# Four chained token layers: attention blocks around a four-layer selective state-space scan

A Trainium2 kernel in Tile, and a series of changes to it. Each change is traced through the code, then its result is given.

The kernel keeps the token activations in SBUF and runs four layers in turn: cross-attention with an FFN, a self/cross/gated block, a selective-scan stack over 576 positions, and a second self/cross/MLP block. TensorE does the projections, transposes, depthwise convolution and the sum over scan states in PSUM; VectorE does the layer-norm statistics, the step-size polynomial and the scans, and ScalarE the exponentials and activations. In `layer2`, `prepare` runs `front` for block `n + 1` from inside `scan` of block `n`, through `between()`, so that the next block's convolution and projections overlap the current scan. Each tag of a pool has a fixed number of slots, a slot passes to the next tile of its tag once every access of the old tile is done, and the framework derives all semaphores from the tile accesses.

## The inputs

The reference program's inputs, by name, type and shape:

~~~text
x: float32 [4, 512, 256]
ctx_768: float32 [4, 64, 192]
L0_xattn_Wq: float32 [256, 256]
L0_xattn_bq: float32 [256]
L0_xattn_Wk: float32 [192, 256]
L0_xattn_bk: float32 [256]
L0_xattn_Wv: float32 [192, 256]
L0_xattn_bv: float32 [256]
L0_xattn_Wo: float32 [256, 256]
L0_xattn_bo: float32 [256]
L0_xattn_ln_g: float32 [256]
L0_xattn_ln_b: float32 [256]
L0_xattn_W1: float32 [256, 1024]
L0_xattn_b1: float32 [1024]
L0_xattn_W2: float32 [1024, 256]
L0_xattn_b2: float32 [256]
L1_xattn_Wq1: float32 [256, 1024]
L1_xattn_Wk1: float32 [256, 1024]
L1_xattn_Wv1: float32 [256, 1024]
L1_xattn_Wo1: float32 [1024, 256]
L1_xattn_bo1: float32 [256]
L1_xattn_Wq2: float32 [256, 1024]
L1_xattn_Wk2: float32 [192, 1024]
L1_xattn_Wv2: float32 [192, 1024]
L1_xattn_Wo2: float32 [1024, 256]
L1_xattn_bo2: float32 [256]
L1_xattn_Wp: float32 [256, 2048]
L1_xattn_bp: float32 [2048]
L1_xattn_Wf: float32 [1024, 256]
L1_xattn_bf: float32 [256]
L1_xattn_g1: float32 [256]
L1_xattn_b1: float32 [256]
L1_xattn_g2: float32 [256]
L1_xattn_b2: float32 [256]
L1_xattn_g3: float32 [256]
L1_xattn_b3: float32 [256]
L2_xattn_pre_w1: float32 [192, 256]
L2_xattn_pre_w2: float32 [256, 256]
L2_xattn_norm_w: float32 [4, 256]
L2_xattn_in_proj_w: float32 [4, 1024, 256]
L2_xattn_conv_w: float32 [4, 512, 4]
L2_xattn_conv_b: float32 [4, 512]
L2_xattn_x_proj_w: float32 [4, 48, 512]
L2_xattn_dt_proj_w: float32 [4, 512, 16]
L2_xattn_dt_proj_b: float32 [4, 512]
L2_xattn_A_log: float32 [4, 512, 16]
L2_xattn_D_param: float32 [4, 512]
L2_xattn_out_proj_w: float32 [4, 256, 512]
L2_xattn_final_norm_w: float32 [256]
L3_xattn_ln1_g: float32 [256]
L3_xattn_ln1_b: float32 [256]
L3_xattn_ln2_g: float32 [256]
L3_xattn_ln2_b: float32 [256]
L3_xattn_ln3_g: float32 [256]
L3_xattn_ln3_b: float32 [256]
L3_xattn_sa_wq: float32 [256, 256]
L3_xattn_sa_bq: float32 [256]
L3_xattn_sa_wk: float32 [256, 256]
L3_xattn_sa_bk: float32 [256]
L3_xattn_sa_wv: float32 [256, 256]
L3_xattn_sa_bv: float32 [256]
L3_xattn_sa_wo: float32 [256, 256]
L3_xattn_sa_bo: float32 [256]
L3_xattn_ca_wq: float32 [256, 256]
L3_xattn_ca_bq: float32 [256]
L3_xattn_ca_wk: float32 [256, 192]
L3_xattn_ca_bk: float32 [256]
L3_xattn_ca_wv: float32 [256, 192]
L3_xattn_ca_bv: float32 [256]
L3_xattn_ca_wo: float32 [256, 256]
L3_xattn_ca_bo: float32 [256]
L3_xattn_mlp_w1: float32 [1024, 256]
L3_xattn_mlp_b1: float32 [1024]
L3_xattn_mlp_w2: float32 [256, 1024]
L3_xattn_mlp_b2: float32 [256]
~~~

## The kernel

This version passes the check below.

~~~python
from contextlib import ExitStack
import concourse.bass as bass
import concourse.tile as tile
from concourse import mybir
from concourse.masks import make_identity
from concourse._compat import with_exitstack
F32 = mybir.dt.float32
AF = mybir.ActivationFunctionType
ALU = mybir.AluOpType
AX = mybir.AxisListType
PSUM = bass.MemoryType.PSUM
DRAM = bass.MemoryType.DRAM
P = 128
B = 4
T = 512
NT = B * T // P
TPB = T // P
D = 256
DC = D // P
S = 64
CP = 96
H = 16
FF = 1024
L = 4
E = 512
EC = E // P
NS = 16
R = 16
TS = S + T
TH = TS // 2
NR = TS // CP
EPS = 1e-5
LOG1P = [
    1.0,
    -0.4999949336051941,
    0.3331909775733948,
    -0.2484298199415207,
    0.19106006622314453,
    -0.13663244247436523,
    0.07822593301534653,
    -0.029505226761102676,
    0.005232691299170256,
]
_COLS = [
    ("l0_bq", 2), ("l0_bk", 2), ("l0_g", 2), ("l0_b", 2), ("l0_b1", 8),
    ("l1_g1", 2), ("l1_b1", 2), ("l1_g2", 2), ("l1_b2", 2), ("l1_g3", 2), ("l1_b3", 2), ("l1_bp", 16),
    ("l2_nw", 2 * L), ("l2_cb", EC * L), ("l2_dtb", EC * L), ("l2_D", EC * L), ("l2_cw", EC * L * 4),
    ("l2_A", EC * L * NS),
    ("l3_g1", 2), ("l3_b1", 2), ("l3_g2", 2), ("l3_b2", 2), ("l3_g3", 2), ("l3_b3", 2),
    ("l3_bq", 4), ("l3_bk", 4), ("l3_cbq", 2), ("l3_cbk", 2), ("l3_mb1", 8),
    ("mask", 8),
]
_COL = {}
_n = 0
for _name, _w in _COLS:
    _COL[_name] = (_n, _w)
    _n += _w
NCOL = _n
_ROWS = ["l0_bv", "l0_bo", "l0_b2", "l1_bo1", "l1_bo2", "l1_bf", "l2_fw", "l3_bv", "l3_bo", "l3_cbv", "l3_cbo", "l3_mb2"]
_ROW = {name: i for i, name in enumerate(_ROWS)}
@with_exitstack
def kernel_body(ctx: ExitStack, tc: tile.TileContext, t: dict, out: bass.AP):
    nc = tc.nc
    keep = ctx.enter_context(tc.tile_pool(name="keep", bufs=1))
    ident = keep.tile([P, P], F32, name="ident")
    make_identity(nc, ident)
    cols = keep.tile([P, NCOL], F32, name="cols")
    nc.scalar.dma_start(out=cols, in_=t["cols"])
    ctxT = keep.tile([CP, 2, B, 2, S], F32, name="ctxT")
    nc.scalar.dma_start(out=ctxT, in_=t["ctxT"].rearrange("(c p) b r s -> p c b r s", p=CP))
    mean_w = keep.tile([P, 1], F32, name="mean_w")
    nc.gpsimd.memset(mean_w, 1.0 / D)
    def col(name, i=0, n=1):
        at = _COL[name][0] + i
        return cols[:, at : at + n]
    def row(pool, name):
        r = pool.tile([P, D], F32, name=f"row_{name}")
        nc.scalar.dma_start(out=r, in_=t["rows"][_ROW[name]].partition_broadcast(P))
        return r
    def load_w(pool, name, shape, p=P, src=None, **kw):
        w = pool.tile(shape, F32, name=f"w_{name}", **kw)
        nc.sync.dma_start(out=w, in_=(t[name] if src is None else src).rearrange("(c p) n -> p c n", p=p))
        return w
    turn = [0]
    def affine(dst, src, mul=None, add=None):
        turn[0] += 1
        if turn[0] % 2:
            if mul is None and add is None:
                nc.vector.tensor_copy(dst, src)
            elif mul is None:
                nc.vector.tensor_scalar(dst, src, add, None, ALU.add)
            elif add is None:
                nc.vector.tensor_scalar(dst, src, mul, None, ALU.mult)
            else:
                nc.vector.tensor_scalar(dst, src, mul, add, ALU.mult, ALU.add)
        else:
            nc.scalar.activation(
                dst, src, AF.Identity, scale=1.0 if mul is None else mul, bias=0.0 if add is None else add
            )
    def matmul_k(dst, pairs):
        n = len(pairs)
        for i, (a, b) in enumerate(pairs):
            nc.tensor.matmul(dst, a, b, start=(i == 0), stop=(i == n - 1))
    def ln_stats(pool, src):
        mv = pool.tile([P, NT, 2], F32, name="ln_mv", tag="ln_mv")
        for i in range(NT):
            st = pool.tile([P, 6], F32, name="ln_st", tag="ln_st", bufs=4)
            nc.vector.bn_stats(out=st, in_=src[:, i, :])
            nc.vector.bn_aggr(out=mv[:, i, :], in_=st)
        rstd = pool.tile([P, NT], F32, name="ln_rstd", tag="ln_rstd")
        nc.vector.tensor_scalar(rstd, mv[:, :, 1], EPS, None, ALU.add)
        nc.scalar.activation(rstd, rstd, AF.Sqrt)
        nc.vector.reciprocal(rstd, rstd)
        return mv, rstd
    def transposed(pool, psum, src, name, g=None, bb=None):
        dst = pool.tile([P, DC, T], F32, name=name, tag=name, bufs=2)
        for c in range(DC):
            ps = psum.tile([P, T], F32, name="ps_tr", tag="pt")
            for j in range(TPB):
                nc.tensor.transpose(ps[:, j * P : (j + 1) * P], src[:, j, c * P : (c + 1) * P], ident)
            affine(dst[:, c, :], ps, None if g is None else col(g, c), None if bb is None else col(bb, c))
        return dst
    def ln_T(pool, psum, src, stats, b, g, bb):
        mv, rstd = stats
        xn = pool.tile([P, TPB, D], F32, name="xn", tag="xn")
        for j in range(TPB):
            i = b * TPB + j
            nc.vector.tensor_scalar(
                xn[:, j, :], src[:, i, :], mv[:, i, 0:1], rstd[:, i : i + 1], ALU.subtract, ALU.mult
            )
        return transposed(pool, psum, xn, "hT", g, bb)
    def out_proj(psum, AT, Wo, n, j, add, dst):
        po = psum.tile([P, T], F32, name="ps_wo", tag="o")
        matmul_k(po[:, :D], [(AT[:, c, j * P : (j + 1) * P], Wo[:, c, :]) for c in range(n)])
        nc.vector.tensor_add(dst, po[:, :D], add)
    def cross_kv(pool, psum, Wk, Wv, hd, bk=None, bv=None):
        nch = H * hd // P
        hpc = P // hd
        Kbd = pool.tile([P, nch, B, hpc, S], F32, name="Kbd")
        Vbd = pool.tile([P, B, H // 2, 2, hd], F32, name="Vbd")
        nc.gpsimd.memset(Vbd, 0.0)
        if hd == 64:
            nc.gpsimd.memset(Kbd, 0.0)
        for m in range(nch):
            ps = psum.tile([P, T], F32, name="ps_k", tag="pt")
            matmul_k(
                ps[:, : B * S],
                [(Wk[:, c, m * P : (m + 1) * P], ctxT[:, c, :, 0, :]) for c in range(2)],
            )
            psb = ps[:, : B * S].rearrange("p (b s) -> p b s", b=B)
            if hd == 64:
                for j in range(2):
                    q = slice(j * 64, (j + 1) * 64)
                    nc.vector.tensor_copy(Kbd[q, m, :, j, :], psb[q])
            else:
                kT = pool.tile([P, B, S], F32, name="kT_c", tag="kT_c", bufs=2)
                nc.vector.tensor_scalar(kT, psb, col(bk, m), None, ALU.add)
                nc.vector.tensor_mul(
                    Kbd[:, m],
                    kT.unsqueeze(2).broadcast_to([P, B, hpc, S]),
                    col("mask", 0, 8).unsqueeze(1).unsqueeze(3).broadcast_to([P, B, hpc, S]),
                )
        for b in range(B):
            ps = psum.tile([P, 2, T], F32, name="ps_v", tag="big")
            w = H * hd
            for n0 in range(0, w, T):
                n1 = min(w, n0 + T)
                matmul_k(
                    ps[:, n0 // T, : n1 - n0],
                    [(ctxT[:, c, b].rearrange("p r s -> p (r s)"), Wv[:, c, n0:n1]) for c in range(2)],
                )
            psv = ps.rearrange("p a n -> p (a n)")[:, :w].rearrange("p (h r d) -> p h r d", r=2, d=hd)
            for r in range(2):
                q = slice(r * 64, (r + 1) * 64)
                if bv is None:
                    nc.scalar.copy(Vbd[q, b, :, r, :], psv[q, :, r, :])
                else:
                    bvv = bv.rearrange("p (h r d) -> p h r d", r=2, d=hd)
                    nc.vector.tensor_add(Vbd[q, b, :, r, :], psv[q, :, r, :], bvv[q, :, r, :])
        return Kbd, Vbd
    def cross_group(pool, psum, qT, j0, b, Kbd, Vbd, hd, Wo, add, dst):
        nch = H * hd // P
        w = (P // hd) * S
        pT = pool.tile([P, H // 2, 2, P], F32, name="pT", tag="pT", bufs=2)
        for jj in range(2):
            j = j0 + jj
            ps = psum.tile([P, 2, T], F32, name="ps_s", tag="big")
            psf = ps.rearrange("p a n -> p (a n)")
            for m in range(nch):
                nc.tensor.matmul(
                    psf[:, m * w : (m + 1) * w],
                    qT[:, m, j * P : (j + 1) * P],
                    Kbd[:, m, b].rearrange("p h s -> p (h s)"),
                    start=True,
                    stop=True,
                )
            sc = psf.rearrange("p (h s) -> p h s", h=H)
            nm = pool.tile([P, H], F32, name="nm", tag="nm", bufs=3)
            nc.vector.tensor_reduce(nm, sc, AX.X, ALU.max, negate=True)
            pr = pool.tile([P, H, S], F32, name="pr", tag="pr", bufs=2)
            nc.vector.tensor_add(pr, sc, nm.unsqueeze(2).broadcast_to([P, H, S]))
            nc.scalar.activation(pr, pr, AF.Exp)
            rs = pool.tile([P, H], F32, name="rs", tag="rs", bufs=3)
            nc.vector.tensor_reduce(rs, pr, AX.X, ALU.add)
            nc.vector.reciprocal(rs, rs)
            nc.vector.tensor_mul(pr, pr, rs.unsqueeze(2).broadcast_to([P, H, S]))
            prf = pr.rearrange("p h s -> p (h s)")
            for g in range(2):
                pp = psum.tile([P, 4, P], F32, name="ps_pt", tag="pt")
                for c in range(4):
                    k = 4 * g + c
                    nc.tensor.transpose(pp[:, c, :], prf[:, k * P : (k + 1) * P], ident)
                affine(pT[:, 4 * g : 4 * g + 4, jj, :], pp)
        AT = pool.tile([P, nch, 2 * P], F32, name="AT", tag="AT", bufs=2)
        ppc = P // (2 * hd)
        for m in range(nch):
            po = psum.tile([P, T], F32, name="ps_o", tag="o")
            for k in range(ppc):
                nc.tensor.matmul(
                    po[k * 2 * hd : (k + 1) * 2 * hd, : 2 * P],
                    Vbd[:, b, m * ppc + k].rearrange("p r d -> p (r d)"),
                    pT[:, m * ppc + k].rearrange("p j n -> p (j n)"),
                    start=True,
                    stop=True,
                )
            affine(AT[:, m, :], po[:, : 2 * P])
        for jj in range(2):
            i = b * TPB + j0 + jj
            out_proj(psum, AT, Wo, nch, jj, add(i), dst(i))
    def self_group(pool, psum, b, qT, kT, V, hd, stride, Wo, x_res):
        hpc = P // stride
        AT = pool.tile([P, 4, T], F32, name="AT", tag="AT")
        for m in range(4):
            pTs = [pool.tile([P, TPB, T], F32, name="pT", tag="pT", bufs=hpc + 1) for _ in range(hpc)]
            for i in range(TPB):
                for j0 in range(0, hpc, 2):
                    ps = psum.tile([P, 2, T], F32, name="ps_s", tag="big")
                    for j in range(2):
                        q = slice((j0 + j) * stride, (j0 + j) * stride + hd)
                        nc.tensor.matmul(
                            ps[:, j, :], qT[q, m, i * P : (i + 1) * P], kT[q, m, :], start=True, stop=True
                        )
                    nm = pool.tile([P, 2], F32, name="nm", tag="nm", bufs=4)
                    nc.vector.tensor_reduce(nm, ps, AX.X, ALU.max, negate=True)
                    pr = pool.tile([P, 2, T], F32, name="pr", tag="pr", bufs=3)
                    rs = pool.tile([P, 2], F32, name="rs", tag="rs", bufs=4)
                    for j in range(2):
                        nc.scalar.activation(
                            pr[:, j, :], ps[:, j, :], AF.Exp, bias=nm[:, j : j + 1], accum_out=rs[:, j : j + 1]
                        )
                    nc.vector.reciprocal(rs, rs)
                    for j in range(2):
                        nc.vector.tensor_scalar(pr[:, j, :], pr[:, j, :], rs[:, j : j + 1], None, ALU.mult)
                    for j in range(2):
                        pp = psum.tile([P, TPB, P], F32, name="ps_pt", tag="pt")
                        for c in range(TPB):
                            nc.tensor.transpose(pp[:, c, :], pr[:, j, c * P : (c + 1) * P], ident)
                        affine(pTs[j0 + j][:, :, i * P : (i + 1) * P], pp)
            po = psum.tile([P, T], F32, name="ps_o", tag="o")
            for c in range(TPB):
                for j in range(hpc):
                    h = m * hpc + j
                    nc.tensor.matmul(
                        po[j * stride : (j + 1) * stride, :],
                        V[:, c, h * stride : (h + 1) * stride],
                        pTs[j][:, c, :],
                        start=(c == 0),
                        stop=(c == TPB - 1),
                    )
            affine(AT[:, m, :], po)
        for j in range(TPB):
            x = x_res[:, b * TPB + j, :]
            out_proj(psum, AT, Wo, 4, j, x, x)
    def project_T(psum, dst, W, hT, scale=None, bias=None, m0=0):
        for m in range(0, dst.shape[1], 2):
            ps = psum.tile([P, 2, T], F32, name="ps_q", tag="big")
            for k in range(2):
                at = (m0 + m + k) * P
                matmul_k(ps[:, k, :], [(W[:, c, at : at + P], hT[:, c, :]) for c in range(DC)])
            if bias is None:
                affine(dst[:, m : m + 2, :], ps, scale)
            else:
                for k in range(2):
                    b_col = col(bias, m0 + m + k)
                    if scale is None:
                        nc.vector.tensor_scalar(dst[:, m + k, :], ps[:, k, :], b_col, None, ALU.add)
                    else:
                        nc.vector.tensor_scalar(dst[:, m + k, :], ps[:, k, :], b_col, scale, ALU.add, ALU.mult)
    def ffn(pool, psum, hT, W1, b1, W2, b, x_res, store=None):
        gT = pool.tile([P, FF // P, T], F32, name="gT", tag="gT", bufs=2)
        for f in range(0, FF // P, 2):
            ps = psum.tile([P, 2, T], F32, name="ps_f", tag="big")
            for k in range(2):
                at = (f + k) * P
                matmul_k(ps[:, k, :], [(W1[:, c, at : at + P], hT[:, c, :]) for c in range(DC)])
                nc.scalar.activation(gT[:, f + k, :], ps[:, k, :], AF.Gelu, bias=col(b1, f + k))
        ffn_out(psum, gT, W2, b, x_res, store)
    def ffn_out(psum, gT, W2, b, x_res, store=None):
        for j in range(TPB):
            po = psum.tile([P, T], F32, name="ps_w2", tag="o")
            matmul_k(
                po[:, :D], [(gT[:, f, j * P : (j + 1) * P], W2[:, f, :]) for f in range(FF // P)]
            )
            x = x_res[:, b * TPB + j, :]
            nc.vector.tensor_add(x, po[:, :D], x)
            if store is not None:
                store(b * TPB + j, x)
    def add_bias(x_res, bias, i):
        nc.gpsimd.tensor_add(x_res[:, i, :], x_res[:, i, :], bias)
    def layer0(X, psum):
        with ExitStack() as st:
            wp = st.enter_context(tc.tile_pool(name="w0", bufs=1))
            Wq = load_w(wp, "L0_Wq", [P, DC, D])
            for b in range(B):
                nc.sync.dma_start(
                    out=X[:, b * TPB : (b + 1) * TPB, :],
                    in_=t["x"][b].rearrange("(j p) d -> p j d", p=P),
                )
            Wk = load_w(wp, "L0_Wk", [CP, 2, D], CP)
            Wv = load_w(wp, "L0_Wv", [CP, 2, D], CP)
            Wo = load_w(wp, "L0_Wo", [P, DC, D])
            W1 = load_w(wp, "L0_W1", [P, DC, FF])
            W2 = load_w(wp, "L0_W2", [P, FF // P, D])
            bv, bo, b2 = (row(wp, n) for n in ("l0_bv", "l0_bo", "l0_b2"))
            keep0 = st.enter_context(tc.tile_pool(name="k0", bufs=1))
            out0 = keep0.tile([P, NT, D], F32, name="out0")
            with tc.tile_pool(name="a0", bufs=1) as pool:
                Kbd, Vbd = cross_kv(pool, psum, Wk, Wv, 16, "l0_bk", bv)
                for b in range(B):
                    xT = transposed(pool, psum, X[:, b * TPB : (b + 1) * TPB, :], "xT")
                    qT = pool.tile([P, DC, T], F32, name="qT", tag="qT", bufs=2)
                    project_T(psum, qT, Wq, xT, 0.25, "l0_bq")
                    for j in range(0, TPB, 2):
                        cross_group(
                            pool, psum, qT, j, b, Kbd, Vbd, 16, Wo, lambda i: bo, lambda i: out0[:, i, :]
                        )
            with tc.tile_pool(name="f0", bufs=1) as pool:
                stats = ln_stats(pool, out0)
                for i in range(NT):
                    nc.gpsimd.tensor_add(X[:, i, :], X[:, i, :], out0[:, i, :])
                    add_bias(X, b2, i)
                for b in range(B):
                    hT = ln_T(pool, psum, out0, stats, b, "l0_g", "l0_b")
                    ffn(pool, psum, hT, W1, "l0_b1", W2, b, X)
    def layer1(X, psum, wp, w):
        with ExitStack() as st:
            pool = st.enter_context(tc.tile_pool(name="a1s", bufs=1))
            bo1 = row(pool, "l1_bo1")
            stats = ln_stats(pool, X)
            for b in range(B):
                hT = ln_T(pool, psum, X, stats, b, "l1_g1", "l1_b1")
                for i in range(b * TPB, (b + 1) * TPB):
                    add_bias(X, bo1, i)
                for g in range(2):
                    qT = pool.tile([P, 4, T], F32, name="qT", tag="qT", bufs=2)
                    kT = pool.tile([P, 4, T], F32, name="kT", tag="kT", bufs=2)
                    V = pool.tile([P, TPB, T], F32, name="V", tag="V", bufs=2)
                    project_T(psum, qT, w["Wq1"], hT, 0.125, m0=4 * g)
                    project_T(psum, kT, w["Wk1"], hT, m0=4 * g)
                    for j in range(0, TPB, 2):
                        ps = psum.tile([P, 2, T], F32, name="ps_v", tag="big")
                        for k in range(2):
                            at = (j + k) * P
                            matmul_k(
                                ps[:, k, :],
                                [(hT[:, c, at : at + P], w["Wv1"][:, c, g * T : (g + 1) * T]) for c in range(DC)],
                            )
                        affine(V[:, j : j + 2, :], ps)
                    if b == B - 1 and g == 1:
                        for n in ("Wv2", "Wo2"):
                            w[n] = load_l1(wp, n)
                    self_group(pool, psum, b, qT, kT, V, 64, 64, w["Wo1"][:, 4 * g : 4 * g + 4, :], X)
        with ExitStack() as st:
            pool = st.enter_context(tc.tile_pool(name="a1c", bufs=1))
            bo2 = row(pool, "l1_bo2")
            for n in ("Wpa", "Wpg"):
                w[n] = load_l1(wp, n)
            Kbd, Vbd = cross_kv(pool, psum, w["Wk2"], w["Wv2"], 64)
            stats = ln_stats(pool, X)
            for b in range(B):
                hT = ln_T(pool, psum, X, stats, b, "l1_g2", "l1_b2")
                for i in range(b * TPB, (b + 1) * TPB):
                    add_bias(X, bo2, i)
                qT = pool.tile([P, 8, T], F32, name="qT", tag="qT")
                project_T(psum, qT, w["Wq2"], hT, 0.125)
                if b == B - 1:
                    w["Wf"] = load_l1(wp, "Wf")
                for j in range(0, TPB, 2):
                    cross_group(
                        pool, psum, qT, j, b, Kbd, Vbd, 64, w["Wo2"], lambda i: X[:, i, :], lambda i: X[:, i, :]
                    )
        with ExitStack() as st:
            pool = st.enter_context(tc.tile_pool(name="a1f", bufs=1))
            bf = row(pool, "l1_bf")
            stats = ln_stats(pool, X)
            for b in range(B):
                hT = ln_T(pool, psum, X, stats, b, "l1_g3", "l1_b3")
                for i in range(b * TPB, (b + 1) * TPB):
                    add_bias(X, bf, i)
                gT = pool.tile([P, FF // P, T], F32, name="gT", tag="gT", bufs=2)
                for f in range(FF // P):
                    at = f * P
                    ps = psum.tile([P, 2, T], F32, name="ps_f", tag="big")
                    for k, n in ((1, "Wpg"), (0, "Wpa")):
                        matmul_k(ps[:, k, :], [(w[n][:, c, at : at + P], hT[:, c, :]) for c in range(DC)])
                    ge = pool.tile([P, T], F32, name="ge", tag="ge", bufs=3)
                    nc.scalar.activation(ge, ps[:, 1, :], AF.Gelu, bias=col("l1_bp", 8 + f))
                    nc.vector.scalar_tensor_tensor(
                        gT[:, f, :], ps[:, 0, :], col("l1_bp", f), ge, ALU.add, ALU.mult
                    )
                ffn_out(psum, gT, w["Wf"], b, X)
    def load_l1(wp, n):
        if n in ("Wk2", "Wv2"):
            return load_w(wp, f"L1_{n}", [CP, 2, FF], CP, tag="w8")
        if n in ("Wo1", "Wo2", "Wf"):
            return load_w(wp, f"L1_{n}", [P, FF // P, D], tag="w8")
        if n in ("Wpa", "Wpg"):
            half = 0 if n == "Wpa" else FF
            return load_w(wp, f"L1_{n}", [P, DC, FF], src=t["L1_Wp"][:, half : half + FF], tag="w8")
        return load_w(wp, f"L1_{n}", [P, DC, FF], tag="w8")
    def to_features(X, hT, psum):
        for b in range(B):
            for c in range(DC):
                ps = psum.tile([P, T], F32, name="ps_tr", tag="pt")
                for j in range(TPB):
                    nc.tensor.transpose(
                        ps[:, j * P : (j + 1) * P], X[:, b * TPB + j, c * P : (c + 1) * P], ident
                    )
                affine(hT[:, c, b, S:], ps)
    def halves(ps):
        return ps[:, :, :TH]
    def split(ap):
        return ap.rearrange("p (a n) -> p a n", a=2)
    def layer2(hT):
        with ExitStack() as st:
            wl = st.enter_context(tc.tile_pool(name="w2", bufs=2))
            one = st.enter_context(tc.tile_pool(name="a2one", bufs=1))
            pool = st.enter_context(tc.tile_pool(name="a2", bufs=2))
            dram = st.enter_context(tc.tile_pool(name="scr", bufs=3, space=DRAM))
            psum = st.enter_context(tc.tile_pool(name="ps2", bufs=2, space=PSUM))
            A = one.tile([P, L, EC, NS], F32, name="A")
            Af = A.rearrange("p l c s -> p (l c s)")
            nc.scalar.activation(Af, col("l2_A", 0, L * EC * NS), AF.Exp)
            nc.vector.tensor_scalar(Af, Af, -1.0, None, ALU.mult)
            w1 = load_w(pool, "L2_pre_w1", [CP, 2, D], CP, tag="dA")
            w2 = load_w(pool, "L2_pre_w2", [P, DC, D], tag="dBu")
            u = pool.tile([P, DC, B * S], F32, name="u", tag="h")
            for m in range(DC):
                ps = psum.tile([P, 2, T], F32, name="ps_p", tag="m")
                matmul_k(
                    ps[:, 0, : B * S],
                    [(w1[:, c, m * P : (m + 1) * P], ctxT[:, c, :, 0, :]) for c in range(2)],
                )
                nc.scalar.activation(u[:, m, :], ps[:, 0, : B * S], AF.Silu)
            for m in range(DC):
                ps = psum.tile([P, 2, T], F32, name="ps_p", tag="m")
                matmul_k(ps[:, 0, : B * S], [(w2[:, c, m * P : (m + 1) * P], u[:, c, :]) for c in range(DC)])
                nc.vector.tensor_copy(hT[:, m, :, :S], ps[:, 0, : B * S].rearrange("p (b s) -> p b s", b=B))
            def in_proj(w, hn, m):
                ps = psum.tile([P, 2, T], F32, name="ps_in", tag="m")
                for a in range(2):
                    matmul_k(
                        ps[:, a, :TH],
                        [(w["in"][:, c, m * P : (m + 1) * P], hn[:, c, a * TH : (a + 1) * TH]) for c in range(DC)],
                    )
                return ps
            def front(l, b, w):
                h = hT[:, :, b, :]
                sq = pool.tile([P, DC, TS], F32, name="sq", tag="sq", bufs=1)
                nc.scalar.activation(sq, h, AF.Square)
                ps = psum.tile([P, 2, T], F32, name="ps_r", tag="m")
                for i in range(NR):
                    matmul_k(
                        ps[:CP, 0, i : i + 1], [(sq[:, c, i * CP : (i + 1) * CP], mean_w) for c in range(DC)]
                    )
                rstd = pool.tile([CP, NR], F32, name="rstd", tag="rstd")
                nc.vector.tensor_scalar(rstd, ps[:CP, 0, :NR], EPS, None, ALU.add)
                nc.scalar.activation(rstd, rstd, AF.Sqrt)
                nc.vector.reciprocal(rstd, rstd)
                ps = psum.tile([P, 2, T], F32, name="ps_rb", tag="m")
                for i in range(NR):
                    o = (i % 3) * CP
                    nc.tensor.matmul(
                        ps[:, i // 3, o : o + CP],
                        rstd[:, i : i + 1].broadcast_to([CP, P]),
                        ident[:CP, :CP],
                        start=True,
                        stop=True,
                    )
                hn = pool.tile([P, DC, TS], F32, name="hn", tag="hn", bufs=1)
                for c in range(DC):
                    nc.vector.scalar_tensor_tensor(
                        split(hn[:, c, :]), split(h[:, c, :]), col("l2_nw", l * DC + c), halves(ps), ALU.mult, ALU.mult
                    )
                xi = pool.tile([P, EC, TS], F32, name="xi", tag="xi")
                for m in range(EC):
                    ps = in_proj(w, hn, m)
                    xp = pool.tile([P, 3 + TS], F32, name="xp", tag="xp")
                    nc.gpsimd.memset(xp[:, 0:3], 0.0)
                    nc.scalar.copy(split(xp[:, 3:]), halves(ps))
                    ps = psum.tile([P, 2, T], F32, name="ps_cv", tag="m")
                    for a in range(2):
                        matmul_k(
                            ps[:, a, :TH],
                            [(w["dg"][:, m, j, :], xp[:, a * TH + j : a * TH + j + TH]) for j in range(4)],
                        )
                    nc.scalar.activation(split(xi[:, m, :]), halves(ps), AF.Silu, bias=col("l2_cb", l * EC + m))
                ps = psum.tile([P, 2, T], F32, name="ps_x", tag="m")
                for a in range(2):
                    matmul_k(
                        ps[: R + 2 * NS, a, :TH],
                        [(w["xp"][:, m, :], xi[:, m, a * TH : (a + 1) * TH]) for m in range(EC)],
                    )
                xd = pool.tile([R + 2 * NS, TS], F32, name="xd", tag="xd")
                nc.scalar.copy(split(xd), ps[: R + 2 * NS, :, :TH])
                scr = dram.tile([NS, 2, TS], F32, name="scr", tag="scr")
                for k in range(2):
                    nc.sync.dma_start(out=scr[:, k, :], in_=xd[R + k * NS : R + (k + 1) * NS, :])
                return hn, xi, xd, scr, [step_size(l, m, w, xd, xi) for m in (0, 1)]
            def gate(w, hn):
                zs = pool.tile([P, EC, TS], F32, name="zs", tag="zs", bufs=1)
                for m in range(EC):
                    nc.scalar.activation(split(zs[:, m, :]), halves(in_proj(w, hn, EC + m)), AF.Silu)
                return zs
            def step_size(l, m, w, xd, xi):
                ps = psum.tile([P, 2, T], F32, name="ps_dt", tag="m")
                for a in range(2):
                    nc.tensor.matmul(
                        ps[:, a, :TH],
                        w["dt"][:, m * P : (m + 1) * P],
                        xd[:R, a * TH : (a + 1) * TH],
                        start=True,
                        stop=True,
                    )
                bias = col("l2_dtb", l * EC + m)
                e = pool.tile([P, TS], F32, name="e", tag="e")
                nc.scalar.activation(split(e), halves(ps), AF.Abs, bias=bias)
                nc.scalar.activation(e, e, AF.Exp, scale=-1.0)
                relu = pool.tile([P, TS], F32, name="relu", tag="relu")
                nc.vector.tensor_scalar(split(relu), halves(ps), bias, 0.0, ALU.add, ALU.max)
                acc = pool.tile([P, TS], F32, name="acc", tag="acc", bufs=1)
                nc.vector.tensor_scalar(acc, e, LOG1P[-1], None, ALU.mult)
                for c in LOG1P[-2::-1]:
                    nc.vector.scalar_tensor_tensor(acc, acc, c, e, ALU.add, ALU.mult)
                dt = pool.tile([P, TS], F32, name="dt", tag="dt", bufs=4)
                nc.vector.tensor_add(dt, acc, relu)
                dtx = pool.tile([P, TS], F32, name="dtx", tag="dtx", bufs=4)
                nc.vector.tensor_mul(dtx, dt, xi[:, m, :])
                return dt, dtx
            def scan(l, b, w, hn, xi, xd, scr, dts, between):
                for pair in range(EC // 2):
                    ms = (2 * pair, 2 * pair + 1)
                    if pair == 0:
                        zs = gate(w, hn)
                    ys = [psum.tile([P, 2, T], F32, name="ps_y", tag="y") for _ in ms]
                    for s in range(0, NS, 2):
                        bc = pool.tile([P, 2, 2, TS], F32, name="bc", tag="bc", bufs=3)
                        nc.sync.dma_start(out=bc, in_=scr[s : s + 2].partition_broadcast(P))
                        for m, (dt, dtx), y in zip(ms, dts, ys):
                            dA = pool.tile([P, 2, TS], F32, name="dA", tag="dA")
                            dBu = pool.tile([P, 2, TS], F32, name="dBu", tag="dBu")
                            hs = pool.tile([P, 2, TS], F32, name="hs", tag="h")
                            for k in range(2):
                                nc.scalar.activation(dA[:, k, :], dt, AF.Exp, scale=A[:, l, m, s + k : s + k + 1])
                            nc.vector.tensor_mul(
                                dBu, dtx.unsqueeze(1).broadcast_to([P, 2, TS]), bc[:, :, 0, :]
                            )
                            for k in range(2):
                                nc.vector.tensor_tensor_scan(
                                    hs[:, k, :], dA[:, k, :], dBu[:, k, :], 0.0, ALU.mult, ALU.add
                                )
                            nc.vector.tensor_mul(hs, hs, bc[:, :, 1, :])
                            for k in range(2):
                                for a in range(2):
                                    nc.tensor.matmul(
                                        y[:, a, :TH],
                                        ident,
                                        hs[:, k, a * TH : (a + 1) * TH],
                                        start=(s + k == 0),
                                        stop=(s + k == NS - 1),
                                    )
                    for m, y in zip(ms, ys):
                        yx = pool.tile([P, TS], F32, name="yx", tag="yx", bufs=1)
                        nc.vector.scalar_tensor_tensor(
                            split(yx), split(xi[:, m, :]), col("l2_D", l * EC + m), halves(y), ALU.mult, ALU.add
                        )
                        nc.vector.tensor_mul(zs[:, m, :], yx, zs[:, m, :])
                    if pair == 0:
                        dts = [step_size(l, m, w, xd, xi) for m in (2, 3)]
                        between()
                for c in range(DC):
                    ps = psum.tile([P, 2, T], F32, name="ps_out", tag="m")
                    for a in range(2):
                        matmul_k(
                            ps[:, a, :TH],
                            [
                                (w["out"][:, m, c * P : (c + 1) * P], zs[:, m, a * TH : (a + 1) * TH])
                                for m in range(EC)
                            ],
                        )
                    h = split(hT[:, c, b, :])
                    nc.vector.tensor_add(h, halves(ps), h)
            def load_layer(l):
                w = {
                    "in": load_w(wl, "in", [P, DC, 2 * E], src=t["L2_in"][l], tag="in"),
                    "xp": load_w(wl, "xp", [P, EC, R + 2 * NS], src=t["L2_xp"][l], tag="xp"),
                    "out": load_w(wl, "out", [P, EC, D], src=t["L2_out"][l], tag="out"),
                }
                w["dt"] = wl.tile([R, E], F32, name="w_dt", tag="dt")
                nc.sync.dma_start(out=w["dt"], in_=t["L2_dt"][l])
                w["dg"] = wl.tile([P, EC, 4, P], F32, name="w_dg", tag="dg", bufs=1)
                for m in range(EC):
                    nc.gpsimd.tensor_mul(
                        w["dg"][:, m],
                        ident.unsqueeze(1).broadcast_to([P, 4, P]),
                        col("l2_cw", (l * EC + m) * 4, 4).unsqueeze(2).broadcast_to([P, 4, P]),
                    )
                return w
            ahead = {}
            def prepare(n):
                if n == L * B:
                    return
                l, b = divmod(n, B)
                w = load_layer(l) if b == 0 else ahead[n - 1][0]
                ahead[n] = (w, *front(l, b, w))
            prepare(0)
            for n in range(L * B):
                scan(*divmod(n, B), *ahead[n], lambda: prepare(n + 1))
    def to_tokens(hT, X, pool, psum):
        fw = row(pool, "l2_fw")
        ss = pool.tile([P, NT], F32, name="ss")
        for b in range(B):
            for j in range(TPB):
                i = b * TPB + j
                ps = psum.tile([P, T], F32, name="ps_tr", tag="pt")
                for c in range(DC):
                    nc.tensor.transpose(
                        ps[:, c * P : (c + 1) * P], hT[:, c, b, S + j * P : S + (j + 1) * P], ident
                    )
                sq = pool.tile([P, D], F32, name="sq", tag="sq", bufs=2)
                nc.scalar.activation(sq, ps[:, :D], AF.Square, accum_out=ss[:, i : i + 1])
                nc.vector.tensor_copy(X[:, i, :], ps[:, :D])
        nc.vector.tensor_scalar(ss, ss, 1.0 / D, EPS, ALU.mult, ALU.add)
        nc.scalar.activation(ss, ss, AF.Sqrt)
        nc.vector.reciprocal(ss, ss)
        for i in range(NT):
            nc.vector.scalar_tensor_tensor(X[:, i, :], X[:, i, :], ss[:, i : i + 1], fw, ALU.mult, ALU.mult)
    def layer3(X, psum, wa):
        with ExitStack() as st:
            wp = st.enter_context(tc.tile_pool(name="w3", bufs=1))
            Wcq = load_w(wp, "L3_cq", [P, DC, D])
            Wck = load_w(wp, "L3_ck", [CP, 2, D], CP)
            Wcv = load_w(wp, "L3_cv", [CP, 2, D], CP)
            Wco = load_w(wp, "L3_co", [P, DC, D])
            W1 = load_w(wp, "L3_w1", [P, DC, FF])
            W2 = load_w(wp, "L3_w2", [P, FF // P, D])
            bv, bo, cbv, cbo, mb2 = (row(wp, n) for n in ("l3_bv", "l3_bo", "l3_cbv", "l3_cbo", "l3_mb2"))
            with tc.tile_pool(name="a3s", bufs=1) as pool:
                stats = ln_stats(pool, X)
                for b in range(B):
                    hT = ln_T(pool, psum, X, stats, b, "l3_g1", "l3_b1")
                    for i in range(b * TPB, (b + 1) * TPB):
                        add_bias(X, bo, i)
                    qT = pool.tile([P, 4, T], F32, name="qT", tag="qT", bufs=2)
                    kT = pool.tile([P, 4, T], F32, name="kT", tag="kT", bufs=2)
                    V = pool.tile([P, TPB, T], F32, name="V", tag="V", bufs=2)
                    Vh = V.rearrange("p c (h r) -> p c h r", r=32)
                    nc.gpsimd.memset(Vh[:, :, :, 16:], 0.0)
                    project_T(psum, qT, wa["q"], hT, 0.25, "l3_bq")
                    project_T(psum, kT, wa["k"], hT, None, "l3_bk")
                    for j in range(TPB):
                        ps = psum.tile([P, T], F32, name="ps_v", tag="pt")
                        matmul_k(ps[:, :D], [(hT[:, c, j * P : (j + 1) * P], wa["v"][:, c, :]) for c in range(DC)])
                        nc.vector.tensor_add(
                            Vh[:, j, :, :16],
                            ps[:, :D].rearrange("p (h r) -> p h r", r=16),
                            bv.rearrange("p (h r) -> p h r", r=16),
                        )
                    self_group(pool, psum, b, qT, kT, V, 16, 32, wa["o"], X)
            with tc.tile_pool(name="a3c", bufs=1) as pool:
                Kbd, Vbd = cross_kv(pool, psum, Wck, Wcv, 16, "l3_cbk", cbv)
                stats = ln_stats(pool, X)
                for b in range(B):
                    hT = ln_T(pool, psum, X, stats, b, "l3_g2", "l3_b2")
                    for i in range(b * TPB, (b + 1) * TPB):
                        add_bias(X, cbo, i)
                    qT = pool.tile([P, DC, T], F32, name="qT", tag="qT", bufs=2)
                    project_T(psum, qT, Wcq, hT, 0.25, "l3_cbq")
                    for j in range(0, TPB, 2):
                        cross_group(
                            pool, psum, qT, j, b, Kbd, Vbd, 16, Wco, lambda i: X[:, i, :], lambda i: X[:, i, :]
                        )
            with tc.tile_pool(name="a3f", bufs=1) as pool:
                def store(i, x):
                    nc.sync.dma_start(out=out[i // TPB, (i % TPB) * P : (i % TPB + 1) * P, :], in_=x)
                stats = ln_stats(pool, X)
                for b in range(B):
                    hT = ln_T(pool, psum, X, stats, b, "l3_g3", "l3_b3")
                    for i in range(b * TPB, (b + 1) * TPB):
                        add_bias(X, mb2, i)
                    ffn(pool, psum, hT, W1, "l3_mb1", W2, b, X, store)
    hT_pool = ctx.enter_context(tc.tile_pool(name="hT_pool", bufs=1))
    hT = hT_pool.tile([P, DC, B, TS], F32, name="hT_res")
    with ExitStack() as st:
        wp = st.enter_context(tc.tile_pool(name="w8", bufs=6))
        xp = st.enter_context(tc.tile_pool(name="X1", bufs=1))
        psum = st.enter_context(tc.tile_pool(name="ps1", bufs=2, space=PSUM))
        X = xp.tile([P, NT, D], F32, name="X")
        layer0(X, psum)
        w = {n: load_l1(wp, n) for n in ("Wq1", "Wk1", "Wv1", "Wo1", "Wq2", "Wk2")}
        layer1(X, psum, wp, w)
        to_features(X, hT, psum)
    with ExitStack() as st:
        wp3 = st.enter_context(tc.tile_pool(name="w3a", bufs=1))
        wa = {
            "q": load_w(wp3, "L3_q", [P, DC, 512]),
            "k": load_w(wp3, "L3_k", [P, DC, 512]),
            "v": load_w(wp3, "L3_v", [P, DC, D]),
            "o": load_w(wp3, "L3_o", [P, 4, D]),
        }
        layer2(hT)
        xp = st.enter_context(tc.tile_pool(name="X3", bufs=1))
        psum = st.enter_context(tc.tile_pool(name="ps3", bufs=2, space=PSUM))
        X = xp.tile([P, NT, D], F32, name="X")
        with tc.tile_pool(name="a3n", bufs=1) as pool:
            to_tokens(hT, X, pool, psum)
        layer3(X, psum, wa)
def _layout(a):
    import numpy as np
    def vec(v):
        return v.reshape(-1, P).T
    def heads(w):
        o = np.zeros(w.shape[:-1] + (H, 32), np.float32)
        o[..., :16] = w.reshape(w.shape[:-1] + (H, 16))
        return o.reshape(w.shape[:-1] + (H * 32,))
    l0, l1, l2, l3 = ({k[9:]: v for k, v in a.items() if k.startswith(f"L{i}_xattn_")} for i in range(4))
    c = {
        "l0_bq": vec(l0["bq"]), "l0_bk": vec(l0["bk"]), "l0_g": vec(l0["ln_g"]), "l0_b": vec(l0["ln_b"]),
        "l0_b1": vec(l0["b1"]),
        "l1_g1": vec(l1["g1"]), "l1_b1": vec(l1["b1"]), "l1_g2": vec(l1["g2"]), "l1_b2": vec(l1["b2"]),
        "l1_g3": vec(l1["g3"]), "l1_b3": vec(l1["b3"]), "l1_bp": vec(l1["bp"]),
        "l2_nw": vec(l2["norm_w"]), "l2_cb": vec(l2["conv_b"]), "l2_dtb": vec(l2["dt_proj_b"]),
        "l2_D": vec(l2["D_param"]),
        "l2_cw": l2["conv_w"].reshape(L * EC, P, 4).transpose(1, 0, 2).reshape(P, -1),
        "l2_A": l2["A_log"].reshape(L * EC, P, NS).transpose(1, 0, 2).reshape(P, -1),
        "l3_g1": vec(l3["ln1_g"]), "l3_b1": vec(l3["ln1_b"]), "l3_g2": vec(l3["ln2_g"]), "l3_b2": vec(l3["ln2_b"]),
        "l3_g3": vec(l3["ln3_g"]), "l3_b3": vec(l3["ln3_b"]),
        "l3_bq": vec(heads(l3["sa_bq"])), "l3_bk": vec(heads(l3["sa_bk"])),
        "l3_cbq": vec(l3["ca_bq"]), "l3_cbk": vec(l3["ca_bk"]), "l3_mb1": vec(l3["mlp_b1"]),
        "mask": np.repeat(np.eye(8, dtype=np.float32), 16, axis=0),
    }
    r = {
        "l0_bv": l0["bv"], "l0_bo": l0["bo"], "l0_b2": l0["b2"], "l1_bo1": l1["bo1"], "l1_bo2": l1["bo2"],
        "l1_bf": l1["bf"], "l2_fw": l2["final_norm_w"], "l3_bv": l3["sa_bv"], "l3_bo": l3["sa_bo"],
        "l3_cbv": l3["ca_bv"], "l3_cbo": l3["ca_bo"], "l3_mb2": l3["mlp_b2"],
    }
    ctxT = a["ctx_768"].transpose(2, 0, 1)
    o = {
        "x": a["x"],
        "cols": np.concatenate([c[n] for n, _ in _COLS], axis=1),
        "rows": np.stack([r[n] for n in _ROWS]),
        "ctxT": np.stack([ctxT, ctxT], axis=2),
        "L2_pre_w1": l2["pre_w1"], "L2_pre_w2": l2["pre_w2"],
        "L2_in": l2["in_proj_w"].transpose(0, 2, 1), "L2_out": l2["out_proj_w"].transpose(0, 2, 1),
        "L2_xp": l2["x_proj_w"].transpose(0, 2, 1), "L2_dt": l2["dt_proj_w"].transpose(0, 2, 1),
        "L3_q": heads(l3["sa_wq"].T), "L3_k": heads(l3["sa_wk"].T), "L3_v": l3["sa_wv"].T, "L3_o": heads(l3["sa_wo"]).T,
        "L3_cq": l3["ca_wq"].T, "L3_ck": l3["ca_wk"].T, "L3_cv": l3["ca_wv"].T, "L3_co": l3["ca_wo"].T,
        "L3_w1": l3["mlp_w1"].T, "L3_w2": l3["mlp_w2"].T,
    }
    o.update({f"L0_{n}": l0[n] for n in ("Wq", "Wk", "Wv", "Wo", "W1", "W2")})
    o.update({f"L1_{n}": l1[n] for n in ("Wq1", "Wk1", "Wv1", "Wo1", "Wq2", "Wk2", "Wv2", "Wo2", "Wp", "Wf")})
    return {k: np.ascontiguousarray(v) for k, v in o.items()}
def kernel(**inputs):
    import numpy as np
    import concourse.bacc as bacc
    from concourse.bass_utils import run_bass_kernel_spmd
    arrays = _layout({k: np.asarray(v) for k, v in inputs.items()})
    nc = bacc.Bacc("TRN2", target_bir_lowering=False, num_devices=1)
    t = {
        k: nc.dram_tensor(f"in_{k}", v.shape, mybir.dt.from_np(v.dtype), kind="ExternalInput").ap()
        for k, v in arrays.items()
    }
    out = nc.dram_tensor("out_0", (B, T, D), F32, kind="ExternalOutput").ap()
    with tile.TileContext(nc) as tc:
        kernel_body(tc, t, out)
    r = run_bass_kernel_spmd(nc, [{f"in_{k}": v for k, v in arrays.items()}], core_ids=[0])
    return r.results[0]["out_0"]
~~~

## The check

Each version is built for the chip and then run in the instruction-level simulator with its race detector on. The run must end, and the outputs must be finite and agree with the reference within bounds. A version can fail by a data race (a PSUM bank conflict among them), a semaphore race, a deadlock, NaN or inf, wrong values, a read of memory that it has not written, or a refusal by the build. The simulator fills memory that was never written with NaN and refuses most reads of bytes that still belong to an earlier tile. Tile gives a tile its slot at its first write; tiles of one tag take their slots in the order in which the code first writes them, while other ready work may be reordered; a deadlock over slots is found when the kernel is built.

## Change 1, to the kernel above

~~~diff
--- before.py
+++ after.py
@@ -516,7 +516,7 @@
                 scr = dram.tile([NS, 2, TS], F32, name="scr", tag="scr")
                 for k in range(2):
                     nc.sync.dma_start(out=scr[:, k, :], in_=xd[R + k * NS : R + (k + 1) * NS, :])
-                return hn, xi, xd, scr, [step_size(l, m, w, xd, xi) for m in (0, 1)]
+                return hn, xi, xd, scr
             def gate(w, hn):
                 zs = pool.tile([P, EC, TS], F32, name="zs", tag="zs", bufs=1)
                 for m in range(EC):
@@ -538,18 +538,19 @@
                 nc.scalar.activation(e, e, AF.Exp, scale=-1.0)
                 relu = pool.tile([P, TS], F32, name="relu", tag="relu")
                 nc.vector.tensor_scalar(split(relu), halves(ps), bias, 0.0, ALU.add, ALU.max)
-                acc = pool.tile([P, TS], F32, name="acc", tag="acc", bufs=1)
+                acc = pool.tile([P, TS], F32, name="acc", tag="acc")
                 nc.vector.tensor_scalar(acc, e, LOG1P[-1], None, ALU.mult)
                 for c in LOG1P[-2::-1]:
                     nc.vector.scalar_tensor_tensor(acc, acc, c, e, ALU.add, ALU.mult)
-                dt = pool.tile([P, TS], F32, name="dt", tag="dt", bufs=4)
+                dt = pool.tile([P, TS], F32, name="dt", tag="dt", bufs=3)
                 nc.vector.tensor_add(dt, acc, relu)
-                dtx = pool.tile([P, TS], F32, name="dtx", tag="dtx", bufs=4)
+                dtx = pool.tile([P, TS], F32, name="dtx", tag="dtx", bufs=3)
                 nc.vector.tensor_mul(dtx, dt, xi[:, m, :])
                 return dt, dtx
-            def scan(l, b, w, hn, xi, xd, scr, dts, between):
+            def scan(l, b, w, hn, xi, xd, scr, between):
                 for pair in range(EC // 2):
                     ms = (2 * pair, 2 * pair + 1)
+                    dts = [step_size(l, m, w, xd, xi) for m in ms]
                     if pair == 0:
                         zs = gate(w, hn)
                     ys = [psum.tile([P, 2, T], F32, name="ps_y", tag="y") for _ in ms]
@@ -586,7 +587,6 @@
                         )
                         nc.vector.tensor_mul(zs[:, m, :], yx, zs[:, m, :])
                     if pair == 0:
-                        dts = [step_size(l, m, w, xd, xi) for m in (2, 3)]
                         between()
                 for c in range(DC):
                     ps = psum.tile([P, 2, T], F32, name="ps_out", tag="m")
~~~

The change moves the `step_size` calls from `front` and from the end of pair 0 to the top of each pair in `scan`, gives `acc` the pool's two slots, and cuts `dt` and `dtx` from four slots to three. Two things are to be checked: whether `xd`, `xi` and `w["dt"]` still hold block `n` when pair 1 calls `step_size` after `between()`, and whether three slots serve every live `dt` and `dtx`.

`scan` receives `xd`, `xi` and `w` as arguments, so after `between()` these names still mean block `n`. `between()` runs `front` for block `n + 1`, which writes one new `xi` and one new `xd`; each tag has two slots, so they land beside block `n`'s tiles. The following pair comes from `front` for `n + 2`, called in `scan` of `n + 1`, after block `n`'s last reads. At a layer's end `load_layer` puts the new `w_dt` into the other slot of its tag. Pair 1's `step_size` therefore reads block `n`'s data.

A pair writes two `dt` and two `dtx` and, once `step_size` has read `dt` for `dtx`, reads them only in its own loop over `s`. With three slots a tile waits for the one three before it: `m` 3 for `m` 0's sixteen `AF.Exp` reads in pair 0, the next block's `m` 0 for `m` 1's. Those reads, and the `dBu` reads that a `dtx` waits for, stand earlier in the code and need no waiting tile. In bytes, `acc` adds 2,304 per partition while `dt` and `dtx` give back 4,608, so `a2` shrinks.

Verdict: it passes the check.

Result: the version passed the check.

## Change 2, on top of change 1

~~~diff
--- before.py
+++ after.py
@@ -538,7 +538,7 @@
                 nc.scalar.activation(e, e, AF.Exp, scale=-1.0)
                 relu = pool.tile([P, TS], F32, name="relu", tag="relu")
                 nc.vector.tensor_scalar(split(relu), halves(ps), bias, 0.0, ALU.add, ALU.max)
-                acc = pool.tile([P, TS], F32, name="acc", tag="acc")
+                acc = pool.tile([P, TS], F32, name="acc", tag="acc", bufs=1)
                 nc.vector.tensor_scalar(acc, e, LOG1P[-1], None, ALU.mult)
                 for c in LOG1P[-2::-1]:
                     nc.vector.scalar_tensor_tensor(acc, acc, c, e, ALU.add, ALU.mult)
~~~

The change gives the tag `acc` in `step_size` one slot in place of the pool's default of two. Two things are to be checked: whether the next call's first write of `acc` comes after `nc.vector.tensor_add(dt, acc, relu)` has read the previous one, and whether that add can always get one of the three `dt` slots without waiting on work that needs a later `acc`.

In one call `acc` is written by `nc.vector.tensor_scalar(acc, e, LOG1P[-1], None, ALU.mult)`, updated in place by eight `scalar_tensor_tensor` instructions, and read last by `nc.vector.tensor_add(dt, acc, relu)`. `step_size` returns only `dt, dtx`, so these ten accesses are the tile's whole life. The next call's first write needs the single slot, which passes on only after all ten, so it comes after the add.

The add writes `dt`, which takes the slot of the `dt` three calls earlier. Calls come as `m` 0, 1 at the top of pair 0 and `m` 2, 3 at the top of pair 1. So `m` 3 waits for `m` 0's sixteen `AF.Exp` reads in pair 0; in the next block `m` 0, 1 and 2 wait for this block's `m` 1, 2 and 3. Those reads feed `dA`, the scans and the `y` matmuls, and the two `y` slots return through `yx`. No instruction on that path takes a later `acc`, so the holder of the slot always finishes.

Verdict: it passes the check.

Result: the version passed the check.

## Change 3, to the kernel above

~~~diff
--- before.py
+++ after.py
@@ -538,7 +538,7 @@
                 nc.scalar.activation(e, e, AF.Exp, scale=-1.0)
                 relu = pool.tile([P, TS], F32, name="relu", tag="relu")
                 nc.vector.tensor_scalar(split(relu), halves(ps), bias, 0.0, ALU.add, ALU.max)
-                acc = pool.tile([P, TS], F32, name="acc", tag="acc", bufs=1)
+                acc = pool.tile([P, TS], F32, name="acc", tag="acc")
                 nc.vector.tensor_scalar(acc, e, LOG1P[-1], None, ALU.mult)
                 for c in LOG1P[-2::-1]:
                     nc.vector.scalar_tensor_tensor(acc, acc, c, e, ALU.add, ALU.mult)
~~~

The change drops `bufs=1` from the tile `acc` in `step_size`, so that its tag takes the default of two slots from the pool `a2`. Two things are to be checked: whether all pools open during `layer2` fit in a partition of SBUF with the second `acc` slot, and whether each `step_size` call's polynomial chain and its add into `dt` use the same `acc` tile.

During `layer2` the open SBUF pools are `keep`, `hT_pool`, `w3a`, `w2`, `a2one` and `a2`; `scr` is in DRAM. Before padding, the first five hold 6,452 + 18,432 + 14,336 + 38,400 + 1,024 = 78,644 B per partition. In `a2` a `[P, TS]` tile is 2,304 B. `dA`, `dBu` and `h` take 27,648, `bc` 27,648, `xi` 18,432, `dt` and `dtx` 18,432, `zs` 9,216, `sq` and `hn` 9,216, `e`, `relu` and `xd` 13,824, `yx` 2,304, `xp` and `rstd` 4,680. Two `acc` slots add 4,608, giving 136,008 B.

The Trainium skill's page "SBUF — State Buffer" gives 224 KiB per partition less 16 KiB of descriptor scratch, which is about 212,800 B. The five earlier pools leave about 134,200 B of it, about 1,800 B less than `a2` asks for.

Within a call, `acc` is one local name for the first write, the eight updates and `nc.vector.tensor_add(dt, acc, relu)`, so the chain is consistent. The pool `a2` cannot be placed, and the build stops at its allocation.

Verdict: the build refuses it.

Result: the version was refused by the build.

~~~text
ValueError: Not enough space for pool "a2" with 132.875 kb per partition, max_allocated=0 in MemoryType.SB. There was 131 kb per partition left
  Pool allocated at kernel.py:438
  line 785, in kernel: kernel_body(tc, t, out)
~~~

## Change 4, on top of change 1

~~~diff
--- before.py
+++ after.py
@@ -587,6 +587,7 @@
                         )
                         nc.vector.tensor_mul(zs[:, m, :], yx, zs[:, m, :])
                     if pair == 0:
+                        dts = [step_size(l, m, w, xd, xi) for m in (2, 3)]
                         between()
                 for c in range(DC):
                     ps = psum.tile([P, 2, T], F32, name="ps_out", tag="m")
~~~

The change adds a `step_size` call for channel blocks 2 and 3 before `between()`, while the call at the top of each pair stays. Two things are to be checked: whether the `dts` that pair 1 reads hold the values for blocks 2 and 3, and whether the added `dt` and `dtx` tiles return their slots, three per tag, so that later calls can write theirs.

In pair 0 the added line binds `dts` to tiles for `m` 2 and 3. After `between()`, pair 1 opens with `dts = [step_size(l, m, w, xd, xi) for m in ms]`, `ms` being (2, 3), ahead of its `zip(ms, dts, ys)`. Both calls read block `n`'s `xd`, `xi` and `w["dt"]`, since `front` for `n + 1` writes the other slot of `xi` and `xd`, and a new layer's `w_dt` the other slot of its tag. Pair 1 therefore reads values for blocks 2 and 3.

A block writes six `dt` in the order `m` 0, 1, 2, 3, 2, 3. An added `dt` is read only by `nc.vector.tensor_mul(dtx, dt, xi[:, m, :])`, and that write is the added `dtx`'s only access, so both return their slots within their call. When no slot is free, the next `dt` waits for the accesses of an earlier one, such as `m` 0's or `m` 1's sixteen `AF.Exp` reads in pair 0 or the single read of an added `dt`. Each awaited access stands earlier in the code and needs no later tile.

Verdict: it passes the check.

Result: the version passed the check.

## Change 5, on top of change 2

~~~diff
--- before.py
+++ after.py
@@ -587,6 +587,7 @@
                         )
                         nc.vector.tensor_mul(zs[:, m, :], yx, zs[:, m, :])
                     if pair == 0:
+                        dts = [step_size(l, m, w, xd, xi) for m in (2, 3)]
                         between()
                 for c in range(DC):
                     ps = psum.tile([P, 2, T], F32, name="ps_out", tag="m")
~~~

The change adds a `step_size` call for channel blocks 2 and 3 before `between()`, alongside the call at the top of each pair, with `acc` at one slot. Two things are to be checked: whether successive calls can pass the single `acc` slot on without a circular wait, and whether three slots of `dt` and `dtx` suffice when the added tiles are replaced in `dts` before pair 1 reads it.

A block now makes six `step_size` calls: `m` 0, 1 at the top of pair 0, `m` 2, 3 after its loop, and `m` 2, 3 again at the top of pair 1. Each call's last access of `acc` is `nc.vector.tensor_add(dt, acc, relu)`, and the single slot passes to the next call on it. The only slot which that add waits for is one of `dt`. When no `dt` slot is free, the add waits for the accesses of an earlier `dt`, such as `m` 0's or `m` 1's sixteen `AF.Exp` reads in pair 0's loop or the single read of an added `dt`. All the awaited reads stand earlier in the code and none takes a later `acc`, so no circle forms.

The added `dt` is read once, by `nc.vector.tensor_mul(dtx, dt, xi[:, m, :])`, and the added `dtx` is only written, so both free their slots in their own call. Pair 1 rebinds `dts` before `zip(ms, dts, ys)`. In code order at most two `dt` and two `dtx` await reads in a loop, within three slots, and pair 1's values come from block `n`'s unchanged `xd` and `xi`.

Verdict: it passes the check.

Result: the version passed the check.
